# A change to a kernel

A Trainium2 kernel in raw Bass. Each change is traced through the code before it is run; then its result is given, and at the end why.

## The inputs

From the reference program:

~~~python
kernel_name = 'mk_gnn_ffn_d4_gnn_r32_3b1894'
~~~

The reference program's inputs, by name, type and shape:

~~~text
x: float32 [256, 768]
src: int32 [8192]
dst: int32 [8192]
edge_type_34: int32 [8192]
L0_gnn_W1: float32 [768, 6144]
L0_gnn_a_src1: float32 [8, 768]
L0_gnn_a_dst1: float32 [8, 768]
L0_gnn_b1: float32 [6144]
L0_gnn_W2: float32 [6144, 768]
L0_gnn_a_src2: float32 [1, 768]
L0_gnn_a_dst2: float32 [1, 768]
L0_gnn_b2: float32 [768]
L0_ffn_fc1_w: float32 [96, 768]
L0_ffn_fc1_b: float32 [96]
L0_ffn_fc2_w: float32 [768, 96]
L0_ffn_fc2_b: float32 [768]
L0_ffn_gate_pair: float32 [6, 2, 768]
L0_ffn_atom_in_w: float32 [5, 96, 768]
L0_ffn_atom_in_b: float32 [5, 96]
L0_ffn_atom_out_w: float32 [5, 768, 96]
L0_ffn_atom_out_b: float32 [5, 768]
L0_ffn_balance_bias: float32 [6, 2]
L1_gnn_W1: float32 [768, 6144]
L1_gnn_a_src1: float32 [8, 768]
L1_gnn_a_dst1: float32 [8, 768]
L1_gnn_b1: float32 [6144]
L1_gnn_W2: float32 [6144, 768]
L1_gnn_a_src2: float32 [1, 768]
L1_gnn_a_dst2: float32 [1, 768]
L1_gnn_b2: float32 [768]
L1_ffn_W1: float32 [512, 768]
L1_ffn_b1: float32 [512]
L1_ffn_W2: float32 [768, 512]
L1_ffn_b2: float32 [768]
L1_ffn_Wo: float32 [768, 768]
L1_ffn_bo: float32 [768]
L1_ffn_gamma: float32 [768]
L1_ffn_beta: float32 [768]
L2_gnn_W: float32 [768, 768]
L2_gnn_b: float32 [768]
L2_ffn_router_w: float32 [768, 8]
L2_ffn_router_b: float32 [8]
L2_ffn_w1: float32 [8, 768, 64]
L2_ffn_w2: float32 [8, 768, 64]
L2_ffn_w3: float32 [8, 64, 768]
L3_gnn_W_rel: float32 [34, 768, 768]
L3_gnn_W_root: float32 [768, 768]
L3_gnn_b_rgcn: float32 [768]
L3_gnn_W_gcn: float32 [768, 768]
L3_gnn_b_gcn: float32 [768]
L3_ffn_Wr: float32 [768, 8]
L3_ffn_br: float32 [8]
L3_ffn_W1: float32 [8, 768, 96]
L3_ffn_b1: float32 [8, 96]
L3_ffn_W2: float32 [8, 96, 768]
L3_ffn_b2: float32 [8, 768]
L3_ffn_ln_g: float32 [768]
L3_ffn_ln_b: float32 [768]
~~~

## The kernel

This version passes the check below. Parts that the changes do not touch are left out, as marked.

~~~python
from contextlib import ExitStack, contextmanager
import numpy as np
import concourse.bass as bass
from concourse import mybir
FP32 = mybir.dt.float32
BF16 = mybir.dt.bfloat16
FP32R = mybir.dt.float32r
INT32 = mybir.dt.int32
UINT32 = mybir.dt.uint32
ALU = mybir.AluOpType
ACT = mybir.ActivationFunctionType
AX = mybir.AxisListType
P = 128
N = 256
M = N // P
D = 768
K = D // P
E = 8192
ET = E // P
G = 4
RING = 3
HEADS = 8
REL = 34
HALF = D // 2
NONE = -1.0e30
LN_EPS = 1e-5
DUMP = REL * N * N
ROWS = REL * N + 2 * N
DUPLICATE = 256.0
EXACT = 4096.0
NCLS, ATOMS, FH = 6, 5, 96
INNER = 512
# ... lines 33 to 35 left out
    def __init__(self, eng, sem):
        self.eng, self.sem, self.base, self.n = eng, sem, 0, 0
    def __call__(self, ins):
        ins.then_inc(self.sem, 1)
        self.n += 1
        self.eng.wait_ge(self.sem, self.base + self.n)
    @contextmanager
    def loop(self, first, last, each):
        before = self.n
        with self.eng.Fori(first, last) as i:
            self.base, self.n = (i - first) * each + before, 0
            yield i
            assert self.n == each, self.n
        self.base, self.n = 0, before + (last - first) * each
def gnn_ffn_kernel(nc, t):
    ctx = ExitStack()
    with ctx:
        def sb(name, shape, dt=FP32):
            return ctx.enter_context(nc.sbuf_tensor(name, shape, dt))
        def sem(name):
            return ctx.enter_context(nc.semaphore(name))
# ... lines 57 to 82 left out
        tril = sb("tril", [P, P])
        zero = sb("zero", [P, 512], BF16)
        zrow = sb("zrow", [P, N])
        iota = sb("iota", [P, N], BF16)
# ... lines 87 to 145 left out
        def batches(buf, n):
            return buf[:, 0:RING * G * n // 2].bitcast(BF16).rearrange("p (a g n) -> p a g n", a=RING, g=G)
        all_src, all_dst = batches(spare, N + REL), batches(a_bc[:, :, :].rearrange("p a n -> p (a n)"), N)
        hrow = prob[0:FH + 1, 0, :]
        bank = [ctx.enter_context(nc.psum_tensor(f"bank{i}", [P, 512], FP32)) for i in range(8)]
        table = nc.dram_tensor("table", (ROWS, N), FP32, kind="Internal").ap()
        cells = table.rearrange("r (n o) -> (r n) o", o=1)
        key_rows = nc.dram_tensor("key_rows", (ET // G, G * P), FP32, kind="Internal").ap()
# ... lines 154 to 163 left out
        dve_step, pool_step, act_step = sem("dve_step"), sem("pool_step"), sem("act_step")
# ... lines 165 to 182 left out
        atoms_kept, atoms_t = sem("atoms_kept"), sem("atoms_t")
        g_mm, g_kept, g_high, g_low, g_out = [sem("gcn_" + s) for s in ("mm", "kept", "high", "low", "out")]
        rw_high, rw_low = sem("rw_high"), sem("rw_low")
        r_count, r_mm, r_high, r_low, r_out, r_acc = [sem("rel_" + s) for s in ("count", "mm", "high", "low", "out", "acc")]
        x_many, x_type, x_rows, x_ready = [sem(s) for s in ("x_many", "x_type", "x_rows", "x_ready")]
        w_gathered, ld_excess = [sem("w_gathered_0"), sem("w_gathered_1")], sem("ld_excess")
# ... lines 189 to 191 left out
        def nth(c):
            return c - 1 if c < C_GAT[1] else c - 3
        NTH_GAT = (0, 18)
        SHAPES = {C_FFN0: (P, (3, 3), (ATOMS + 1) * FH), C_FFN0 + 1: (FH + 1, (3, 3), D), C_FFN1: (P, (3, 3), INNER),
                  C_FFN1 + 1: (P, (3, 1), D), C_FFN2: (P, (3, 3), INNER), C_FFN2 + 1: (P, (3, 3), INNER),
                  C_FFN2 + 2: (P, (3, 1), D), C_FFN3 + 1: (HID3 + 1, (3, 3), D), C_FFN3 + 2: (HID3 + 1, (1, 1), D)}
        WHOLE = (P, (3, 3), D)
        def used(c):
            return c + 3
        NCONST = 8
        LD_MID = {1: 16 * 3, 2: 16 * 6, 3: 16 * 11}
        def row_tiles(dram, n):
            return dram.rearrange("(k p) n -> p k n", p=n)
        def flat(ap):
            return ap.rearrange("p a b -> p (a b)")
        NODE_BANKS = [[(3, 0, 512, 0), (5, 0, 256, 512)], [(6, 0, 512, 0), (7, 0, 256, 512)]]
        SUM_BANKS = [[(0, 0, 512, 0), (2, 0, 256, 512)], [(1, 0, 512, 0), (2, 256, 512, 512)]]
        TURNED = [(1, 2, 3), (2, 5, 4), (0, 1, 2), (2, 5, 4), (0, 1, 2), (0, 1, 2), (3, 4, 5), (4, 6, 7), (0, 1, 2)]
        SUMMED = [(0, SUM_BANKS[0][1]), (1, SUM_BANKS[1][1]), (0, SUM_BANKS[0][0]), (1, SUM_BANKS[1][0])]
        HT3 = [[flat(ap[0:HID3 + 1, 2 * j:2 * j + 2, :]) for ap in (hid_hi, hid_lo)] for j in range(3)] + \
              [[ap[0:HID3 + 1, 0, 0:512] for ap in (h_hi, h_lo)]]
        ZT = [flat(ap[0:FH + 1, 2:6, :])[:, 0:ATOMS * P] for ap in (hid_hi, hid_lo)]
        REL_C = [aT_hi, aT_lo]
        REL_BANKS = [[(0, 0, 512, 0), (2, 0, 256, 512)], [(1, 0, 512, 0), (6, 0, 256, 512)]]
        REL_T = [(hid_hi, hid_lo), (xT_hi, xT_lo)]
# ... lines 217 to 232 left out
            def load_chunk(c, dram):
                load(nth(c), dram, SHAPES.get(c, WHOLE))
            def load_key(b):
                sp.wait_ge(b_same, b)
                sp.dma_start(flat(key_row[:, :, :]), key_rows[bass.ds(b, 1), :].rearrange("a n -> (a n)").partition_broadcast(P)).then_inc(ld_key, 16)
            def gat(layer):
                w1, w2, n0 = t[f"L{layer}_gnn_W1"], t[f"L{layer}_gnn_W2"], NTH_GAT[layer]
                load(n0 + 1, w1[:, 0:D])
                if layer == 0:
                    sp.wait_ge(zeroed, 1)
                    sp.dma_start(table.rearrange("(p t) n -> p t n", p=P),
                                 zrow[:, :].unsqueeze(1).to_broadcast([P, ROWS // P, N])).then_inc(cleared, 16)
                with sp.Fori(0, HEADS - 1) as h:
                    load(h * 2 + (n0 + 2), w1[:, bass.ds((h + 1) * D, D)])
                    load(h * 2 + (n0 + 3), w2[bass.ds(h * D, D), :])
                    load_key(h + (HEADS * layer + 1))
                load(n0 + 2 * HEADS, w2[(HEADS - 1) * D:HEADS * D, :])
# ... lines 250 to 270 left out
                sp.dma_start(t["out"][m * P:(m + 1) * P, :], x_sb[:, m, :]).then_inc(stored, 16)
            sp.wait_ge(stored, 16 * M)
        @block.gpsimd
        def _(pool):
            step = Steps(pool, pool_step)
            pool.memset(zrow[:, :], 0.0).then_inc(zeroed, 1)
            pool.memset(ones[:, :], 1.0).then_inc(consts, 1)
            pool.memset(zero[:, :], 0.0).then_inc(consts, 1)
            pool.memset(hat[:, :], 1.0).then_inc(w_used, 2)
            pool.memset(first[:, :], 0.0).then_inc(b_taken, 1)
            for p in range(2):
                pool.memset(small[:, p:p + 1], 0.0).then_inc(w_high[p], 1)
                pool.memset(small[:, 2 + p:3 + p], 0.0).then_inc(w_low[p], 1)
            step(pool.memset(ident[:, :], 0.0))
            step(pool.memset(tril[:, :], DUPLICATE + 1.0))
            pool.affine_select(out=ident[:, :], in_=ident[:, :], compare_op=ALU.not_equal, fill=1.0, base=0,
                               pattern=[[-1, P]], channel_multiplier=1).then_inc(consts, 1)
            pool.affine_select(out=tril[:, :], in_=tril[:, :], compare_op=ALU.is_gt, fill=1.0, base=0,
                               pattern=[[-1, P]], channel_multiplier=1).then_inc(consts, 1)
            pool.iota(iota[:, :], pattern=[[1, N]], base=0, channel_multiplier=0,
                      allow_small_or_imprecise_dtypes=True).then_inc(consts, 1)
            pool.iota(pcol[:, :], pattern=[[0, 1]], base=DUMP, channel_multiplier=1,
                      allow_small_or_imprecise_dtypes=True).then_inc(consts, 1)
            pool.iota(widx[:, :], pattern=[[P, K]], base=0, channel_multiplier=1,
                      allow_small_or_imprecise_dtypes=True).then_inc(consts, 1)
            pool.iota(iota8[:, :], pattern=[[1, 8]], base=-8, channel_multiplier=0,
                      allow_small_or_imprecise_dtypes=True).then_inc(consts, 1)
            def index(b):
                pool.wait_ge(e_added, b * (16 * G) + 16)
                pool.wait_ge(b_first, b + 1)
                pool.tensor_tensor(value[:, :], first[:, :], ones[:, 0:G], ALU.mult)
                step(pool.tensor_tensor(row_f[:, :], spill[:, bass.ds(b * G, G)], again[:, :], ALU.mult))
                pool.sem_inc(b_taken, 1)
                step(pool.tensor_tensor(row_f[:, :], row_f[:, :], key[:, bass.ds(b * G, G)], ALU.add))
                pool.sem_inc(b_turn, 1)
                step(pool.tensor_copy(row_i[:, :], row_f[:, :]))
            def add(b, g):
                pool.wait_ge(e_added, b * (16 * G) + (16 * g + 16))
                pool.sem_inc(b_turn, 1)
                pool.indirect_dma_start(
                    out=cells, out_offset=bass.IndirectOffsetOnAxis(ap=row_i[:, g:g + 1], axis=0),
                    in_=value[:, g:g + 1], in_offset=None, compute_op=ALU.add).then_inc(e_added, 16)
            def batch(b):
                index(b)
                for g in range(G):
                    add(b, g)
            pool.wait_ge(consts, NCONST)
            step(pool.tensor_copy(dump_i[:, :], pcol[:, :]))
            pool.wait_ge(cleared, 16)
            pool.indirect_dma_start(
                out=cells, out_offset=bass.IndirectOffsetOnAxis(ap=dump_i[:, :], axis=0),
                in_=zrow[:, 0:1], in_offset=None, compute_op=ALU.add).then_inc(e_added, 16)
            with step.loop(0, ET // G, 3) as b:
                batch(b)
            pool.wait_ge(x_rows, 1)
            pool.tensor_copy(xrow_i[:, :], xrow_f[:, :]).then_inc(x_ready, 1)
            pool.wait_ge(x_ready, 1)
            n = nth(C_REL + REL)
            for p in range(2):
                pool.wait_ge(w_high[p], n)
                pool.wait_ge(w_low[p], n)
                for k in range(3):
                    pool.indirect_dma_start(
                        out=w_in[:, p, k, :], out_offset=None, in_=t["L3_gnn_W_rel"],
                        in_offset=bass.IndirectOffsetOnAxis(ap=xrow_i[:, 3 * p + k:3 * p + k + 1], axis=0)).then_inc(w_gathered[p], 16)
                if p == 0:
                    pool.wait_ge(e_added, 16 * ET + 16)
                    pool.wait_ge(r_count, REL - 1)
                    for m in range(M):
                        pool.indirect_dma_start(
                            out=ct[:, 0, m, :], out_offset=None, in_=table,
                            in_offset=bass.IndirectOffsetOnAxis(ap=xrow_i[:, K + m:K + m + 1], axis=0)).then_inc(ld_excess, 16)
        @block.tensor
        def _(pe):
            def mm(out, lhsT, rhs, start=True, stop=True, **kw):
                return pe.matmul(out, lhsT, rhs, start=start, stop=stop, **kw)
            def mm3(outs, lhsT, start, stop, **kw):
                for a in range(2):
                    for out, rhs in outs:
                        for b in range(2 - a):
                            last = mm(out, lhsT[a], rhs[b], start and a + b == 0, stop and a == 1, **kw)
                return last
            def part(hi, lo, *idx):
                return hi[idx], lo[idx]
            def weights(n):
                for p in range(2):
                    pe.wait_ge(w_low[p], n + 1)
            def chunk(c):
                weights(nth(c))
            def seed(banks):
                for b in banks:
                    last = mm(bank[b][:, :], zero[:, 0:P], zero[:, :], True, False, skip_group_check=True)
                return last
            def transposed(i):
                for m in range(M):
                    pe.wait_ge(ln_xn, 2 * i + m + 1)
                    for j in range(3):
                        for k in (2 * j, 2 * j + 1):
                            last = pe.transpose(bank[TURNED[i][j]][:, (k % 2) * N + m * P:(k % 2) * N + (m + 1) * P],
                                                xn[:, m, k * P:(k + 1) * P], ident[:, :])
                        if m == M - 1:
                            last.then_inc(ln_t, 1)
            def pair(mark, before, k):
                if k % 2 == 0:
                    pe.wait_ge(mark, before + k // 2 + 1)
            def nodes(m, banks, lhs, rhs, mark=None, before=0):
                n = len(lhs)
                for k in range(n):
                    if mark is not None:
                        pair(mark, before, k)
                    last = mm3([(bank[b][:, c0:c1], rhs(k, o, o + c1 - c0)) for (b, c0, c1, o) in banks[m]],
                               lhs[k], k == 0, k == n - 1)
                return last
            def add(m, lhs, rhs, end=False, mark=None, before=0):
                n = len(lhs)
                for k in range(n):
                    if mark is not None:
                        pair(mark, before, k)
                    last = mm3([(bank[b][:, c0:c1], rhs(k, o, o + c1 - c0)) for (b, c0, c1, o) in SUM_BANKS[m]],
                               lhs[k], False, end and k == n - 1, skip_group_check=True)
                return last
            def node_tile(hi, lo, m, ks):
                return [(hi[:, k, m * P:(m + 1) * P], lo[:, k, m * P:(m + 1) * P]) for k in range(ks)]
            def of_w(half, rows_=P):
                return lambda k, c0, c1: (w_hi[0:rows_, half, k, c0:c1], w_lo[0:rows_, half, k, c0:c1])
            def of_h(sm, c0, c1):
                return h_hi[:, sm, c0:c1], h_lo[:, sm, c0:c1]
            def spread(u):
                pe.wait_ge(scored, u + 1)
                for m in range(M):
                    last = mm(bank[7][:, m * P:(m + 1) * P], scal[:, m:m + 1].to_broadcast([P, P]), ident[:, :])
                last.then_inc(src_row, 1)
            def turn(u):
                pe.wait_ge(normed, u + 1)
                for sm in range(M):
                    for m in range(M):
                        last = pe.transpose(bank[7][:, sm * N + m * P:sm * N + (m + 1) * P], alpha[:, m, sm * P:(sm + 1) * P], ident[:, :])
                last.then_inc(aT_mm, 1)
            def parts_kept(u):
                pe.wait_ge(aT_low, u + 1)
                pe.wait_ge(h_low, u * 2 + 2)
            def gat(layer, between=lambda: None):
                c0, n0, b0 = C_GAT[layer], NTH_GAT[layer], layer * HEADS
                def up(h, n, first=False):
                    for m, banks in ((0, (5, 6)), (1, (3, 4))):
                        if not first:
                            pe.wait_ge(z_kept, (h + HEADS * layer) * 3 + (-2 if m == 0 else 0))
                        if m == 1 and first:
                            between()
                        for k in range(K):
                            if m == 0 and k % 3 == 0:
                                pe.wait_ge(w_low[k // 3], n + 1)
                            if m == 0 and first:
                                pair(ln_low, 6 * layer, k)
                            last = mm3([(bank[banks[j]][:, 0:HALF], part(w_hi, w_lo, slice(0, P), 0, k, slice(j * HALF, (j + 1) * HALF)))
                                        for j in range(2)],
                                       part(xT_hi, xT_lo, slice(0, P), k, slice(m * P, (m + 1) * P)), k == 0, k == K - 1)
                        last.then_inc(*((h_mm, 1) if m == 0 else (w_used, 2 if first else 1)))
                def down(h, n, i0, i1):
                    for i in range(i0, i1):
                        m, k = i // K, i % K
                        if m == 0 and k % 2 == 0:
                            pe.wait_ge(hid_low, (h + HEADS * layer) * 3 + (k // 2 + 1))
                        if m == 0 and k % 3 == 0:
                            pe.wait_ge(w_low[k // 3], n + 1)
                        last = mm3([(bank[b][:, c0_:c1], of_w(1)(k, o, o + c1 - c0_)) for (b, c0_, c1, o) in SUM_BANKS[m]],
                                   part(hid_hi, hid_lo, slice(0, P), k, slice(m * P, (m + 1) * P)), False,
                                   False, skip_group_check=True)
                    if i1 == M * K:
                        last.then_inc(w_used, 1)
                def down_last(h, n):
                    for j in range(3):
                        pe.wait_ge(hid_low, (h + HEADS * layer) * 3 + j + 1)
                    weights(n)
                    for m, (b, c0_, c1, o) in SUMMED:
                        for k in range(K):
                            last = mm3([(bank[b][:, c0_:c1], of_w(1)(k, o, o + c1 - c0_))],
                                       part(hid_hi, hid_lo, slice(0, P), k, slice(m * P, (m + 1) * P)), False,
                                       k == K - 1, skip_group_check=True)
                        if b == 1:
                            last.then_inc(w_used, 2)
                        elif (b, m) != (2, 0):
                            last.then_inc(sum_mm, 1)
                def attend(h):
                    for j, b in enumerate((5, 3, 4)):
                        for k in (2 * j, 2 * j + 1):
                            for sm in range(M):
                                last = mm3([(bank[b][:, (k % 2) * N:(k % 2 + 1) * N], part(aT_hi, aT_lo, slice(0, P), sm))],
                                           of_h(sm, k * P, (k + 1) * P), sm == 0, sm == M - 1)
                        last.then_inc(att_mm, 1)
                up(0, n0 + 1, True)
                if layer == 0:
                    pe.wait_ge(e_mask, 1)
                seed((0, 1, 2))
                spread(9 * layer)
                turn(9 * layer)
                parts_kept(9 * layer)
                attend(0)
                with pe.Fori(1, HEADS) as h:
                    up(h, h * 2 + n0)
                    down(h - 1, h * 2 + (n0 + 1), 0, 3)
                    spread(h + 9 * layer)
                    down(h - 1, h * 2 + (n0 + 1), 3, 8)
                    turn(h + 9 * layer)
                    down(h - 1, h * 2 + (n0 + 1), 8, M * K)
                    parts_kept(h + 9 * layer)
                    attend(h)
                down_last(HEADS - 1, n0 + 2 * HEADS)
                spread(HEADS + 9 * layer)
                pe.wait_ge(h_high, (HEADS + 9 * layer) * 4 + 4)
                turn(HEADS + 9 * layer)
                parts_kept(HEADS + 9 * layer)
                for m in range(M):
                    nodes(m, NODE_BANKS, [part(aT_hi, aT_lo, slice(0, P), sm, slice(m * P, (m + 1) * P)) for sm in range(M)],
                          of_h).then_inc(att2_mm, 1)
            pe.wait_ge(consts, NCONST)
            seed((0,)).then_inc(e_used, RING)
            transposed(0)
            def count():
                pe.wait_ge(key_made, 1)
                pe.transpose(bank[7][0:ET, 0:P], key[:, :], ident[:, :]).then_inc(key_turned, 1)
                seed((1,))
                def count_batch(b, a):
                    pe.wait_ge(e_hot, b + 1)
                    for g in range(G):
                        for m in range(M):
                            last = mm(bank[m][:, 0:N + REL], all_dst[:, a, g, m * P:(m + 1) * P], all_src[:, a, g, :],
                                      False, False, skip_group_check=True)
                    last.then_inc(e_used, 1)
                with pe.Fori(0, ET // G // RING) as i:
                    for a in range(RING):
                        count_batch(i * RING + a, a)
                for a in range(ET // G % RING):
                    count_batch(ET // G // RING * RING + a, a)
                for m in range(M):
                    last = mm(bank[m][:, :], zero[:, 0:P], zero[:, :], False, True, skip_group_check=True)
                last.then_inc(e_cnt, 1)
            gat(0, count)
            transposed(1)
            chunk(C_FFN0)
            for k in range(K):
                pair(ln_low, 3, k)
                last = mm3([(bank[3][0:NCLS, 0:ATOMS * FH], of_w(0)(k, FH, (ATOMS + 1) * FH))],
                           part(xT_hi, xT_lo, slice(0, P), k, slice(0, NCLS)), k == 0, k == K - 1)
            last.then_inc(f_mm[0], 1)
            for k in range(K):
                last = mm3([(bank[4][0:FH, 0:N], part(xT_hi, xT_lo, slice(0, P), k))], of_w(0)(k, 0, FH), k == 0, k == K - 1)
            last.then_inc(w_used, 1)
            pe.wait_ge(atoms_kept, 1)
            for a in range(ATOMS):
                last = pe.transpose(bank[2][0:FH, a * NCLS:(a + 1) * NCLS], atoms[:, a * FH:(a + 1) * FH], ident[0:NCLS, 0:NCLS])
            last.then_inc(atoms_t, 1)
            for sm in range(M):
                for m in range(M):
                    last = pe.transpose(bank[7][:, sm * N + m * P:sm * N + (m + 1) * P], cnt[:, 0, m, sm * P:(sm + 1) * P], ident[:, :])
            last.then_inc(e_cntT, 1)
            pe.wait_ge(f_dve[0], 3)
            mm(bank[5][0:FH + 1, 0:2 * NCLS], ones[0:NCLS, 0:FH + 1], flat(wdiag[:, :, :])).then_inc(f_mm[0], 1)
            pe.wait_ge(f_dve[0], 7)
            chunk(C_FFN0 + 1)
            hid0 = [part(hid_hi, hid_lo, slice(0, FH + 1), 0, slice(m * P, (m + 1) * P)) for m in range(M)]
            nodes(0, NODE_BANKS, [hid0[0]] + [(ZT[0][:, d * P:(d + 1) * P], ZT[1][:, d * P:(d + 1) * P]) for d in range(ATOMS)],
                  of_w(1, FH + 1)).then_inc(f_mm[0], 1)
            pe.wait_ge(e_cntT_low, 1)
            nodes(1, NODE_BANKS, [hid0[1]], of_w(1, FH + 1)).then_inc(w_used, 1)
            transposed(2)
            gat(1)
            transposed(3)
            def columns(count, half, hi, lo, ks, first_bank, marks, mark, before):
                for c in range(count):
                    for k in range(ks):
                        if c == 0:
                            pair(mark, before, k)
                        last = mm3([(bank[first_bank + c // 2][:, (c % 2) * N:(c % 2 + 1) * N], part(hi, lo, slice(0, P), k))],
                                   of_w(half)(k, c * P, (c + 1) * P), k == 0, k == ks - 1)
                    if c % 2:
                        last.then_inc(marks[c // 2], 1)
            chunk(C_FFN1)
            columns(INNER // P, 0, xT_hi, xT_lo, K, 3, (f_mm[1], w_used), ln_low, 9)
            chunk(C_FFN1 + 1)
            columns(K, 1, hid_hi, hid_lo, INNER // P, 5, (f_mm[1], f_mm[1], w_used), f_dve[1], 0)
            chunk(C_FFN1 + 2)
            nodes(0, NODE_BANKS, node_tile(xT_hi, xT_lo, 0, K), of_w(0), f_dve[1], 2).then_inc(f_mm[1], 1)
            nodes(1, NODE_BANKS, node_tile(xT_hi, xT_lo, 1, K), of_w(0)).then_inc(w_used, 1)
            def gcn(s, half, c):
                chunk(c)
                nodes(0, NODE_BANKS, node_tile(xT_hi, xT_lo, 0, K), of_w(half), ln_low, 12 + 9 * s).then_inc(g_mm, 1)
                nodes(1, NODE_BANKS, node_tile(xT_hi, xT_lo, 1, K), of_w(half)).then_inc(w_used, 1)
                pe.wait_ge(e_cntT_low, 1)
                pe.wait_ge(g_low, 2 * s + 2)
                for m in range(M):
                    nodes(m, NODE_BANKS, [part(cntT_hi, cntT_lo, slice(0, P), sm, slice(m * P, (m + 1) * P)) for sm in range(M)],
                          of_h).then_inc(g_out, 1)
            def router(s):
                pe.wait_ge(rw_low, s - 1)
                for m in range(M):
                    for k in range(K):
                        if m == 0:
                            pair(ln_low, 15 + 9 * (s - 2), k)
                        last = mm3([(bank[6][:, m * 8:(m + 1) * 8], part(rw_hi, rw_lo, slice(0, P), slice(k * 8, (k + 1) * 8)))],
                                   part(xT_hi, xT_lo, slice(0, P), k, slice(m * P, (m + 1) * P)), k == 0, k == K - 1)
                last.then_inc(f_mm[s], 1)
            transposed(4)
            gcn(0, 1, C_GCN2)
            transposed(5)
            router(2)
            for half, banks in ((0, (3, 4)), (1, (5, 7))):
                chunk(C_FFN2 + half)
                for m, b in enumerate(banks):
                    for k in range(K):
                        last = mm3([(bank[b][:, :], of_w(half)(k, 0, INNER))], part(xT_hi, xT_lo, slice(0, P), k, slice(m * P, (m + 1) * P)),
                                   k == 0, k == K - 1)
                last.then_inc(w_used, 1)
            pe.wait_ge(x_many, 1)
            mm(bank[1][:, 0:2], ones[:, :], many[:, 0:2]).then_inc(x_type, 1)
            pe.wait_ge(f_dve[2], 2)
            for j in range(2):
                for k in (2 * j, 2 * j + 1):
                    for m in range(M):
                        last = pe.transpose(bank[3 + j][:, (k % 2) * N + m * P:(k % 2) * N + (m + 1) * P],
                                            flat(neg_b[:, 2 * m:2 * m + 2, :])[:, k * P:(k + 1) * P], ident[:, :])
                last.then_inc(f_mm[2], 1)
            chunk(C_FFN2 + 2)
            nodes(0, NODE_BANKS, node_tile(hid_hi, hid_lo, 0, INNER // P), of_w(0), f_dve[2], 2).then_inc(f_mm[2], 1)
            nodes(1, NODE_BANKS, node_tile(hid_hi, hid_lo, 1, INNER // P), of_w(0)).then_inc(w_used, 1)
            transposed(6)
            def product(m, lhs, half, mark=None, before=0):
                for k in range(K):
                    if mark is not None:
                        pair(mark, before, k)
                    last = mm3([(bank[b][:, c0:c1], of_w(half)(k, o, o + c1 - c0)) for (b, c0, c1, o) in REL_BANKS[m]],
                               lhs[k], k == 0, k == K - 1)
                return last
            chunk(C_ROOT)
            pe.wait_ge(x_rows, 1)
            product(0, node_tile(xT_hi, xT_lo, 0, K), 1, ln_low, 18).then_inc(r_out, 1)
            product(1, node_tile(xT_hi, xT_lo, 1, K), 1).then_inc(w_used, 1)
            def mean(r, half):
                pe.wait_ge(r_count, r + 1)
                for j in range(3):
                    for k in (2 * j, 2 * j + 1):
                        for sm in range(M):
                            for b, h in enumerate(of_h(sm, k * P, (k + 1) * P)):
                                last = mm(bank[3 + j][:, (k % 2) * N:(k % 2 + 1) * N], h, REL_C[half][:, sm, :],
                                          sm + b == 0, sm + b == 2)
                    last.then_inc(r_mm, 1)
            def excess():
                pe.wait_ge(r_count, REL + 1)
                for j in range(3):
                    for k in (2 * j, 2 * j + 1):
                        for sm in range(M):
                            for b, h in enumerate(of_h(sm, k * P, (k + 1) * P)):
                                last = mm(bank[3 + j][:, (k % 2) * P:(k % 2 + 1) * P], h, REL_C[0][:, sm, 0:P],
                                          sm + b == 0, sm + b == 2)
                    last.then_inc(r_mm, 1)
            def relation(r, half, following):
                pe.wait_ge(r_low, r * 3 + 3)
                weights(r + nth(C_REL))
                pe.wait_ge(r_acc, r * 2 + 1)
                product(0, node_tile(*REL_T[half], 0, K), half).then_inc(r_out, 1)
                following()
                pe.wait_ge(r_acc, r * 2 + 2)
                product(1, node_tile(*REL_T[half], 1, K), half).then_inc(w_used, 1)
            pe.wait_ge(x_low, 1)
            mean(0, 0)
            with pe.Fori(0, REL // 2 - 1) as i:
                relation(i * 2, 0, lambda: mean(i * 2 + 1, 1))
                relation(i * 2 + 1, 1, lambda: mean(i * 2 + 2, 0))
            relation(REL - 2, 0, lambda: mean(REL - 1, 1))
            relation(REL - 1, 1, excess)
            pe.wait_ge(r_low, REL * 3 + 3)
            weights(REL + nth(C_REL))
            pe.wait_ge(r_acc, REL * 2 + 1)
            product(0, node_tile(*REL_T[0], 0, K), 0).then_inc(w_used, 1)
            transposed(7)
            gcn(1, 1, C_GCN3)
            transposed(8)
            router(3)
            chunk(C_FFN3)
            nodes(0, NODE_BANKS, node_tile(xT_hi, xT_lo, 0, K), of_w(0)).then_inc(f_mm[3], 1)
            pe.wait_ge(f_dve[3], 1)
            nodes(1, NODE_BANKS, node_tile(xT_hi, xT_lo, 1, K), of_w(0)).then_inc(w_used, 1)
            pe.wait_ge(f_dve[3], 3)
            for j in range(4):
                for e in (2 * j, 2 * j + 1):
                    for m in range(M):
                        last = pe.transpose(bank[3 + j][0:HID3 + 1, (e % 2) * N + m * P:(e % 2) * N + (m + 1) * P],
                                            ge[:, m, e, :], ident[:, :])
                last.then_inc(f_mm[3], 1)
            pe.wait_ge(f_dve[3], 7)
            chunk(C_FFN3 + 1)
            chunk(C_FFN3 + 2)
            for m in range(M):
                last = nodes(m, NODE_BANKS, [[ap[:, (e % 2) * N + m * P:(e % 2) * N + (m + 1) * P] for ap in HT3[e // 2]] for e in range(EXP3)],
                             lambda e, a, b: of_w(1 - e // K, HID3 + 1)(e if e < K else (e - K) * 3, a, b))
                last.then_inc(w_used, 1)
        @block.scalar
        def _(act):
            act.dma_start(bias_bc[:, :], t["L0_gnn_b2"].partition_broadcast(P)).then_inc(ld_bias, 16)
            act.dma_start(b1c[:, 0, :], t["L0_gnn_b1"]).then_inc(ld_const, 16)
            act.dma_start(b1c[:, 1, :], t["L1_gnn_b1"]).then_inc(ld_const, 16)
            act.dma_start(bb[:, :], t["L0_ffn_balance_bias"]).then_inc(ld_const, 16)
            act.dma_start(sbias[0:FH, 0:ATOMS + 1], t["ffn0_bias"]).then_inc(ld_const, 16)
            act.dma_start(sbias[:, 6:10], t["L1_ffn_b1"]).then_inc(ld_const, 16)
            act.dma_start(sbias[:, 10:16], t["L1_ffn_b2"]).then_inc(ld_const, 16)
            def row_bc(out, dram, mark):
                act.dma_start(out, dram.partition_broadcast(P)).then_inc(mark, 16)
            def load_heads(layer, h):
                for j, a in enumerate(("a_src1", "a_dst1")):
                    row_bc(a_bc[:, j, :], t[f"L{layer}_gnn_{a}"][bass.ds(h, 1), :].rearrange("a n -> (a n)"), ld_a)
            def load_last(layer):
                for j, a in enumerate(("a_src2", "a_dst2")):
                    row_bc(a_bc[:, j, :], t[f"L{layer}_gnn_{a}"][0, :], ld_a)
            def keep(out, ps, mark, func=ACT.Copy, **kw):
                act.activation(out, ps, func, **kw).then_inc(mark, 1)
            odd_rows = [0, 0]
            def high(n, free, half, shape=WHOLE, parts=(0, 1), loaded=None):
                rows_, tiles, cols = shape
                act.wait_ge(w_used, free)
                for p in parts:
                    act.wait_ge(w_full[p], (n if loaded is None else loaded) * 16)
                    if rows_ % 16:
                        odd_rows[p] += 16
                        act.wait_ge(w_row[p], odd_rows[p])
                    keep(w_hi[0:rows_, half, 3 * p:3 * p + tiles[p], 0:cols], w_in[0:rows_, p, 0:tiles[p], 0:cols], w_high[p])
            def high_chunk(c):
                high(nth(c), used(c - 2), c % 2, SHAPES.get(c, WHOLE), loaded=nth(c) - (1 if c > C_REL + REL else 0))
            deviations = [0]
            def deviation(*tiles):
                for m in tiles:
                    deviations[0] += 1
                    act.wait_ge(ln_var, deviations[0])
                    keep(std[:, m:m + 1], mv[:, m, 1:2], ln_std, ACT.Sqrt, bias=LN_EPS)
            def transposed(i):
                for j in range(3):
                    act.wait_ge(ln_t, 3 * i + j + 1)
                    keep(flat(xT_hi[:, 2 * j:2 * j + 2, :]), bank[TURNED[i][j]][:, :], ln_high)
            def attend(u, ahead):
                act.wait_ge(masked, u + 1)
                for m in range(M):
                    keep(prob[:, m, :], leaky[:, m, :], exped, ACT.Exp, bias=small[:, m:m + 1])
                ahead()
                act.wait_ge(aT_mm, u + 1)
                keep(flat(aT_hi[:, :, :]), bank[7][:, :], aT_high)
            def gat(layer, after):
                c0, n0, b0 = C_GAT[layer], NTH_GAT[layer], layer * HEADS
                def head(h, ahead, first_head=False, last_head=False):
                    u = h + 9 * layer
                    for m, banks in ((0, (5, 6)), (1, (3, 4))):
                        if m == 0:
                            act.wait_ge(h_mm, h + (HEADS * layer + 1))
                        else:
                            act.wait_ge(w_used, h * 2 + used(c0))
                        for out, mark in ((h_sb, h_kept), (h_hi, h_high)):
                            for j in range(2):
                                keep(out[:, m, j * HALF:(j + 1) * HALF], bank[banks[j]][:, 0:HALF], mark)
                    if not last_head:
                        high(h * 2 + (n0 + 2), h * 2 + (c0 + 3), 0, parts=(0,))
                    attend(u, ahead)
                    if not last_head:
                        high(h * 2 + (n0 + 2), h * 2 + (c0 + 3), 0, parts=(1,))
                    n2 = n0 + 2 * HEADS if last_head else h * 2 + (n0 + 3)
                    if last_head:
                        high(n2, h * 2 + (c0 + 4), 1)
                    a = (h + HEADS * layer) * 3
                    for j, b in enumerate((5, 3, 4)):
                        act.wait_ge(att_mm, a + (j + 1))
                        for k in (2 * j, 2 * j + 1):
                            last = act.activation(z_b[:, k, :], bank[b][:, (k % 2) * N:(k % 2 + 1) * N], ACT.Identity,
                                                  bias=b1_head[:, k:k + 1])
                        last.then_inc(z_kept, 1)
                    for j in range(3):
                        act.wait_ge(z_neg, a + (j + 1))
                        keep(neg_b[:, 2 * j:2 * j + 2, :], neg_b[:, 2 * j:2 * j + 2, :], z_exp, ACT.Exp)
                    for j in range(3):
                        act.wait_ge(elu, a + (j + 1))
                        keep(hid_hi[:, 2 * j:2 * j + 2, :], neg_b[:, 2 * j:2 * j + 2, :], hid_high)
                    if not last_head:
                        high(n2, h * 2 + (c0 + 4), 1)
                head(0, lambda: load_heads(layer, 1), first_head=True)
                with act.Fori(1, HEADS - 1) as h:
                    head(h, lambda: load_heads(layer, h + 1))
                head(HEADS - 1, lambda: load_last(layer), last_head=True)
                high(nth(c0 + 18), c0 + 17, 0, SHAPES.get(c0 + 18, WHOLE))
                for i, (m, (b, c0_, c1, o)) in enumerate(SUMMED):
                    act.wait_ge(*((w_used, used(c0 + 17)) if b == 1 else (sum_mm, 2 * layer + max(i, 1))))
                    for out, mark in ((h_sb, h_kept), (h_hi, h_high)):
                        keep(out[:, m, o:o + c1 - c0_], bank[b][:, c0_:c1], mark)
                attend(HEADS + 9 * layer, after)
                high_chunk(c0 + 19)
# ... lines 761 to 822 left out
            def gcn(s, c):
                act.wait_ge(e_dinv, 1)
                for m in range(M):
                    act.wait_ge(*((g_mm, s + 1) if m == 0 else (w_used, used(c))))
                    for out, mark in ((h_sb, g_kept), (h_hi, g_high)):
                        for (b, c0, c1, o) in NODE_BANKS[m]:
                            keep(out[:, m, o:o + c1 - c0], bank[b][:, c0:c1], mark, scale=dinv[:, m:m + 1])
# ... lines 830 to 858 left out
            def load_counts(r, half):
                act.dma_start(ct[:, half, :, :], table[bass.ds(r * N, N), :].rearrange("(m p) n -> p m n", p=P))\
                   .then_inc(ld_ct[half], 16)
            load_counts(0, 0)
            load_counts(1, 1)
            def round_means(r, half, more):
                if more:
                    act.wait_ge(r_count, r + 1)
                    load_counts(r + 2, half)
                high(r + nth(C_REL), r + used(C_REL - 2), half)
                for j in range(3):
                    act.wait_ge(r_mm, r * 3 + (j + 1))
                    keep(flat(REL_T[half][0][:, 2 * j:2 * j + 2, :]), bank[3 + j][:, :], r_high)
            with act.Fori(0, REL // 2 - 1) as i:
                for half in range(2):
                    round_means(i * 2 + half, half, True)
            for r in (REL - 2, REL - 1):
                round_means(r, r % 2, False)
            for p in range(2):
                act.wait_ge(w_gathered[p], 48)
# ... lines 879 to 906 left out
        def _(dve):
            step = Steps(dve, dve_step)
            add_, mul, mx = ALU.add, ALU.mult, ALU.max
            def tt(out, a, b, op):
                return dve.tensor_tensor(out, a, b, op)
            def ts(out, a, s1, op0, s2=None, op1=None):
                return dve.tensor_scalar(out, a, s1, s2, op0, op1) if op1 is not None else dve.tensor_scalar(out, a, s1, None, op0)
            def dot(out, a, b, acc, op0=mul, op1=add_):
                return dve.tensor_tensor_reduce(out=out, in0=a, in1=b, scale=1.0, scalar=0.0, op0=op0, op1=op1, accum_out=acc)
            def low_of(out, whole, high_, mark):
                tt(out, whole, high_.bitcast(FP32), ALU.subtract).then_inc(mark, 1)
            def low(n, half, shape=WHOLE, parts=(0, 1)):
                rows_, tiles, cols = shape
                for p in parts:
                    dve.wait_ge(w_high[p], n + 1)
                    low_of(w_lo[0:rows_, half, 3 * p:3 * p + tiles[p], 0:cols], w_in[0:rows_, p, 0:tiles[p], 0:cols],
                           w_hi[0:rows_, half, 3 * p:3 * p + tiles[p], 0:cols], w_low[p])
            def low_chunk(c, parts=(0, 1)):
                low(nth(c), c % 2, SHAPES.get(c, WHOLE), parts)
            moments_taken = [0]
            def moments(buf, m):
                for j in range(2):
                    last = dve.bn_stats(stats[:, m, j, :], buf[:, m, j * HALF:(j + 1) * HALF])
                step(last)
                dve.bn_aggr(mv[:, m, :], flat(stats[:, m, :, :])).then_inc(ln_var, 1)
                moments_taken[0] += 1
                dve.wait_ge(ln_std, moments_taken[0])
                step(dve.reciprocal(rstd[:, m:m + 1], std[:, m:m + 1]))
# ... lines 935 to 946 left out
            def normalise(m):
                moments(x_sb, m)
                ts(xn[:, m, :], x_sb[:, m, :], mv[:, m, 0:1], ALU.subtract, rstd[:, m:m + 1], mul).then_inc(ln_xn, 1)
            def transposed(i):
                for j in range(3):
                    dve.wait_ge(ln_high, 3 * i + j + 1)
                    low_of(flat(xT_lo[:, 2 * j:2 * j + 2, :]), bank[TURNED[i][j]][:, :], flat(xT_hi[:, 2 * j:2 * j + 2, :]), ln_low)
            def turned(i, bias=None):
                dve.wait_ge(ln_xn, 2 * i + 2)
                transposed(i)
                if bias is not None:
                    dve.wait_ge(ld_bias, 16 * (bias + 1))
                    for m in range(M):
                        last = tt(x_sb[:, m, :], x_sb[:, m, :], bias_bc[:, :], add_)
                    step(last)
            def scores(u, layer, ahead, together=False):
                dve.wait_ge(ld_a, u * 32 + 32)
                def h_parts(m):
                    dve.wait_ge(h_high, u * 4 + (m + 3 if together else 2 * m + 2))
                    low_of(h_lo[:, m, :], h_sb[:, m, :], h_hi[:, m, :], h_low)
# ... lines 967 to 979 left out
                step(dve.scalar_tensor_tensor(flat(leaky[:, :, :]), flat(score[:, :, :]), 0.2, flat(score[:, :, :]), mul, mx))
                dve.tensor_reduce(small[:, 0:M], leaky[:, :, :], AX.X, mx, negate=True).then_inc(masked, 1)
                h_parts(1)
                for m in range(M):
# ... lines 984 to 1006 left out
            def gat(layer):
                c0, n0 = C_GAT[layer], NTH_GAT[layer]
                step(ts(flat(mask[:, :, :]), flat(cnt[:, layer, :, :]), 0.0, ALU.is_equal, NONE, mul))
                def head(h, first_head=False, last_head=False):
                    b = h + HEADS * layer
                    step(dve.tensor_copy(b1_head[:, :], b1c[:, layer, bass.ds(h * K, K)]))
                    scores(h + 9 * layer, layer, lambda: None if last_head else low(h * 2 + (n0 + 2), 0, parts=(0,)))
                    if last_head:
                        low(n0 + 2 * HEADS, 1)
                    else:
                        low(h * 2 + (n0 + 2), 0, parts=(1,))
                    a = (h + HEADS * layer) * 3
                    for j in range(3):
                        dve.wait_ge(z_kept, a + (j + 1))
                        ts(flat(neg_b[:, 2 * j:2 * j + 2, :]), flat(z_b[:, 2 * j:2 * j + 2, :]), 0.0, ALU.min).then_inc(z_neg, 1)
                    for j in range(3):
                        dve.wait_ge(z_exp, a + (j + 1))
                        dve.scalar_tensor_tensor(flat(neg_b[:, 2 * j:2 * j + 2, :]), flat(neg_b[:, 2 * j:2 * j + 2, :]), -1.0,
                                                 flat(z_b[:, 2 * j:2 * j + 2, :]), add_, mx).then_inc(elu, 1)
                    if not last_head:
                        batch_firsts(b)
                    for j in range(3):
                        dve.wait_ge(hid_high, a + (j + 1))
                        low_of(hid_lo[:, 2 * j:2 * j + 2, :], neg_b[:, 2 * j:2 * j + 2, :], hid_hi[:, 2 * j:2 * j + 2, :], hid_low)
                    if last_head:
                        batch_firsts(b)
                    else:
                        low(h * 2 + (n0 + 3), 1)
                head(0, first_head=True)
                with step.loop(1, HEADS - 1, 9 + layer) as h:
                    head(h)
                head(HEADS - 1, last_head=True)
                low_chunk(c0 + 18)
                scores(HEADS + 9 * layer, layer, lambda: None, together=True)
                low_chunk(c0 + 19, parts=(0,))
                def stream(m):
                    dve.wait_ge(att2_mm, 2 * layer + m + 1)
                    return to_stream(m)
                both(stream)
            def to_stream(m):
                for (b, c0, c1, o) in NODE_BANKS[m]:
                    last = tt(x_sb[:, m, o:o + c1 - c0], x_sb[:, m, o:o + c1 - c0], bank[b][:, c0:c1], add_)
                return last
# ... lines 1050 to 1138 left out
            def ffn0_out(m):
                dve.wait_ge(*((f_mm[0], 3) if m == 0 else (w_used, used(C_FFN0 + 1))))
                return to_stream(m)
# ... lines 1142 to 1144 left out
            def plus_beta():
                for m in range(M):
                    last = tt(x_sb[:, m, :], x_sb[:, m, :], beta_bc[:, :], add_)
                step(last)
# ... lines 1149 to 1182 left out
            for m in range(M):
                dve.wait_ge(*((f_mm[1], 4) if m == 0 else (w_used, used(C_FFN1 + 2))))
                step(affine_out(m, True))
                normalise(m)
            def gcn_low(s):
                for m in range(M):
                    dve.wait_ge(g_kept, 4 * s + 2 * m + 2)
                    dve.wait_ge(g_high, 4 * s + 2 * m + 2)
                    low_of(h_lo[:, m, :], h_sb[:, m, :], h_hi[:, m, :], g_low)
                dve.wait_ge(rw_high, s + 1)
                low_of(rw_lo[:, :], rw[:, :], rw_hi[:, :], rw_low)
            def gcn_out(s):
                def stream(m):
                    dve.wait_ge(g_out, 2 * s + m + 1)
                    for (b, c0, c1, o) in NODE_BANKS[m]:
                        xs = x_sb[:, m, o:o + c1 - c0]
                        last = dve.scalar_tensor_tensor(xs, bank[b][:, c0:c1], dinv[:, m:m + 1], xs, mul, add_)
                    return last
                both(stream)
# ... lines 1202 to 1206 left out
            def bc(ap):
                return ap.to_broadcast([P, M, 8])
            i8 = iota8[:, :].unsqueeze(1).to_broadcast([P, M, 8])
            def first_max(p, o):
                step(dve.tensor_reduce(lg[:, o, :, 0], lg[:, p, :, :], AX.X, mx))
                step(tt(lg[:, o + 1, :, :], lg[:, p, :, :], bc(lg[:, o, :, 0:1]), ALU.is_equal))
                step(tt(lg[:, o + 1, :, :], lg[:, o + 1, :, :], i8, mul))
                step(dve.tensor_reduce(lg[:, o + 2, :, 0], lg[:, o + 1, :, :], AX.X, ALU.min))
                step(tt(lg[:, o + 3, :, :], i8, bc(lg[:, o + 2, :, 0:1]), ALU.is_equal))
# ... lines 1216 to 1254 left out
            def counts(half, landed):
                dve.wait_ge(ld_ct[half], landed)
                ts(flat(REL_C[half][:, :, :]), flat(ct[:, half, :, :]), EXACT, ALU.min).then_inc(r_count, 1)
            def excess(landed):
                dve.wait_ge(ld_excess, landed)
                step(ts(flat(prob[:, :, :]), flat(ct[:, 0, :, :]), -EXACT, add_, 0.0, mx))
                tt(REL_C[0][:, :, 0:P], prob[:, :, 0:P], prob[:, :, P:N], add_).then_inc(r_count, 1)
            def summed(u, m):
                dve.wait_ge(*((r_out, u + 1) if m == 0 else (w_used, u + used(C_ROOT))))
            def root(m):
                summed(0, m)
                for (b, c0, c1, o) in REL_BANKS[m]:
                    last = tt(xn[:, m, o:o + c1 - c0], bank[b][:, c0:c1], hbias_bc[:, o:o + c1 - c0], add_)
                last.then_inc(r_acc, 1)
            def weighted(m, banks, weight):
                for (b, c0, c1, o) in banks:
                    xs = xn[:, m, o:o + c1 - c0]
                    last = dve.scalar_tensor_tensor(xs, bank[b][:, c0:c1], weight, xs, mul, add_)
                return last
            def accumulate(r, m):
                summed(r + 1, m)
                weighted(m, REL_BANKS[m], rinv[:, m, bass.ds(r, 1)]).then_inc(r_acc, 1)
            def mean_low(r, half):
                for j in range(3):
                    dve.wait_ge(r_high, r * 3 + (j + 1))
                    low_of(flat(REL_T[half][1][:, 2 * j:2 * j + 2, :]), bank[3 + j][:, :],
                           flat(REL_T[half][0][:, 2 * j:2 * j + 2, :]), r_low)
# ... lines 1282 to 1348 left out
            for m in range(M):
                dve.wait_ge(w_used, used(C_FFN3 + 1 + m))
                affine_out(m, False).then_inc(out_ready, 1)
                dve.wait_ge(out_ready, m + 1)
def kernel(**inputs):
# ... lines 1354 to 1357 left out
    def put(name, v):
        arrays[name] = np.ascontiguousarray(v)
# ... lines 1360 to 1385 left out
    put("ffn3_out", np.concatenate([a["L3_ffn_W2"], a["L3_ffn_b2"][:, None, :]], 1).reshape(-1, D))
    nc = bacc.Bacc("TRN2", target_bir_lowering=False, num_devices=1)
    t = {}
    for name, v in arrays.items():
        t[name] = nc.dram_tensor(name, v.shape, mybir.dt.from_np(v.dtype), kind="ExternalInput").ap()
    t["out"] = nc.dram_tensor("out", (N, D), FP32, kind="ExternalOutput").ap()
# ... lines 1392 to 1395 left out
~~~

## The check

Each version is built for the chip and then run in the instruction-level simulator with its race detector on. The run must end, and the outputs must be finite and agree with the reference within bounds. A version can fail by a data race, a semaphore race, a deadlock, NaN or inf, wrong values, a read of memory that it has not written, or a refusal by the build. The simulator fills memory that was never written with NaN and refuses most reads of bytes that still belong to an earlier tile. The race detector takes semaphore waits and drains, with what follows from them, as order. Queue order serves between TensorE's matmuls and transposes, except in the row-tile case below; on another engine it does not order a compute instruction's write after an earlier compute instruction's read, whatever the distance. It also counts as data races, when nothing orders them, two engines on one PSUM bank and 32-partition quadrant, reads included; two matmuls from different row tiles of one tiling mode into one bank and quadrant; and two Pool instructions in which different Q7 cores both read or both write the same 16 partitions, the cores being counted from each operand's start partition. A wait on an engine's compute instruction covers its earlier compute instructions. Most reads of SBUF or PSUM bytes last written under another tensor's name are refused, padding included.

## Change 1, to the kernel above

~~~diff
--- before.py
+++ after.py
@@ -361,8 +361,12 @@
                 for b in banks:
                     last = mm(bank[b][:, :], zero[:, 0:P], zero[:, :], True, False, skip_group_check=True)
                 return last
-            def transposed(i):
-                for m in range(M):
+            def idle(b, n):
+                for _ in range(n):
+                    mm(bank[b][:, :], zero[:, 0:P], zero[:, :])
+            def transposed(i, b=4, n=(0, 0)):
+                for m in range(M):
+                    idle(b, n[m])
                     pe.wait_ge(ln_xn, 2 * i + m + 1)
                     for j in range(3):
                         for k in (2 * j, 2 * j + 1):
@@ -439,6 +443,8 @@
                     if i1 == M * K:
                         last.then_inc(w_used, 1)
                 def down_last(h, n):
+                    for _ in range(26):
+                        mm(bank[1][:, :], zero[:, 0:P], zero[:, :], False, False, skip_group_check=True)
                     for j in range(3):
                         pe.wait_ge(hid_low, (h + HEADS * layer) * 3 + j + 1)
                     weights(n)
@@ -463,7 +469,9 @@
                     pe.wait_ge(e_mask, 1)
                 seed((0, 1, 2))
                 spread(9 * layer)
+                seed((0,) * 22)
                 turn(9 * layer)
+                seed((0,) * 5)
                 parts_kept(9 * layer)
                 attend(0)
                 with pe.Fori(1, HEADS) as h:
@@ -476,7 +484,9 @@
                     parts_kept(h + 9 * layer)
                     attend(h)
                 down_last(HEADS - 1, n0 + 2 * HEADS)
+                idle(4, 4)
                 spread(HEADS + 9 * layer)
+                idle(4, 20)
                 pe.wait_ge(h_high, (HEADS + 9 * layer) * 4 + 4)
                 turn(HEADS + 9 * layer)
                 parts_kept(HEADS + 9 * layer)
@@ -486,6 +496,7 @@
             pe.wait_ge(consts, NCONST)
             seed((0,)).then_inc(e_used, RING)
             transposed(0)
+            seed((0,) * 12)
             def count():
                 pe.wait_ge(key_made, 1)
                 pe.transpose(bank[7][0:ET, 0:P], key[:, :], ident[:, :]).then_inc(key_turned, 1)
@@ -506,7 +517,7 @@
                     last = mm(bank[m][:, :], zero[:, 0:P], zero[:, :], False, True, skip_group_check=True)
                 last.then_inc(e_cnt, 1)
             gat(0, count)
-            transposed(1)
+            transposed(1, n=(11, 0))
             chunk(C_FFN0)
             for k in range(K):
                 pair(ln_low, 3, k)
@@ -526,6 +537,7 @@
             last.then_inc(e_cntT, 1)
             pe.wait_ge(f_dve[0], 3)
             mm(bank[5][0:FH + 1, 0:2 * NCLS], ones[0:NCLS, 0:FH + 1], flat(wdiag[:, :, :])).then_inc(f_mm[0], 1)
+            idle(0, 19)
             pe.wait_ge(f_dve[0], 7)
             chunk(C_FFN0 + 1)
             hid0 = [part(hid_hi, hid_lo, slice(0, FH + 1), 0, slice(m * P, (m + 1) * P)) for m in range(M)]
@@ -533,9 +545,9 @@
                   of_w(1, FH + 1)).then_inc(f_mm[0], 1)
             pe.wait_ge(e_cntT_low, 1)
             nodes(1, NODE_BANKS, [hid0[1]], of_w(1, FH + 1)).then_inc(w_used, 1)
-            transposed(2)
+            transposed(2, n=(16, 0))
             gat(1)
-            transposed(3)
+            transposed(3, n=(11, 0))
             def columns(count, half, hi, lo, ks, first_bank, marks, mark, before):
                 for c in range(count):
                     for k in range(ks):
@@ -556,6 +568,7 @@
                 chunk(c)
                 nodes(0, NODE_BANKS, node_tile(xT_hi, xT_lo, 0, K), of_w(half), ln_low, 12 + 9 * s).then_inc(g_mm, 1)
                 nodes(1, NODE_BANKS, node_tile(xT_hi, xT_lo, 1, K), of_w(half)).then_inc(w_used, 1)
+                idle(4, 8)
                 pe.wait_ge(e_cntT_low, 1)
                 pe.wait_ge(g_low, 2 * s + 2)
                 for m in range(M):
@@ -570,9 +583,9 @@
                         last = mm3([(bank[6][:, m * 8:(m + 1) * 8], part(rw_hi, rw_lo, slice(0, P), slice(k * 8, (k + 1) * 8)))],
                                    part(xT_hi, xT_lo, slice(0, P), k, slice(m * P, (m + 1) * P)), k == 0, k == K - 1)
                 last.then_inc(f_mm[s], 1)
-            transposed(4)
+            transposed(4, n=(22, 21))
             gcn(0, 1, C_GCN2)
-            transposed(5)
+            transposed(5, n=(12, 0))
             router(2)
             for half, banks in ((0, (3, 4)), (1, (5, 7))):
                 chunk(C_FFN2 + half)
@@ -583,6 +596,7 @@
                 last.then_inc(w_used, 1)
             pe.wait_ge(x_many, 1)
             mm(bank[1][:, 0:2], ones[:, :], many[:, 0:2]).then_inc(x_type, 1)
+            idle(0, 6)
             pe.wait_ge(f_dve[2], 2)
             for j in range(2):
                 for k in (2 * j, 2 * j + 1):
@@ -593,7 +607,7 @@
             chunk(C_FFN2 + 2)
             nodes(0, NODE_BANKS, node_tile(hid_hi, hid_lo, 0, INNER // P), of_w(0), f_dve[2], 2).then_inc(f_mm[2], 1)
             nodes(1, NODE_BANKS, node_tile(hid_hi, hid_lo, 1, INNER // P), of_w(0)).then_inc(w_used, 1)
-            transposed(6)
+            transposed(6, 0, (9, 5))
             def product(m, lhs, half, mark=None, before=0):
                 for k in range(K):
                     if mark is not None:
@@ -633,6 +647,7 @@
                 product(1, node_tile(*REL_T[half], 1, K), half).then_inc(w_used, 1)
             pe.wait_ge(x_low, 1)
             mean(0, 0)
+            idle(7, 7)
             with pe.Fori(0, REL // 2 - 1) as i:
                 relation(i * 2, 0, lambda: mean(i * 2 + 1, 1))
                 relation(i * 2 + 1, 1, lambda: mean(i * 2 + 2, 0))
@@ -644,12 +659,13 @@
             product(0, node_tile(*REL_T[0], 0, K), 0).then_inc(w_used, 1)
             transposed(7)
             gcn(1, 1, C_GCN3)
-            transposed(8)
+            transposed(8, n=(25, 0))
             router(3)
             chunk(C_FFN3)
             nodes(0, NODE_BANKS, node_tile(xT_hi, xT_lo, 0, K), of_w(0)).then_inc(f_mm[3], 1)
             pe.wait_ge(f_dve[3], 1)
             nodes(1, NODE_BANKS, node_tile(xT_hi, xT_lo, 1, K), of_w(0)).then_inc(w_used, 1)
+            idle(4, 16)
             pe.wait_ge(f_dve[3], 3)
             for j in range(4):
                 for e in (2 * j, 2 * j + 1):
~~~

### Trace

1. The hunks, in order.
   - New `idle(b, n)`: n bf16 matmuls of `zero` by `zero` over all of bank b, start and stop both True, no semaphore. `transposed(i, b=4, n=(0, 0))` calls it before each `ln_xn` wait.
   - `down_last`: 26 zero matmuls into bank 1, start False.
   - `gat`: `seed((0,) * 22)` after the first `spread`, `seed((0,) * 5)` after the first `turn`; `idle(4, 4)` and `idle(4, 20)` around the last `spread`.
   - After `transposed(0)`: `seed((0,) * 12)`.
   - `transposed(1)`, `(2)`, `(3)`, `(4)`, `(5)`, `(8)` idle on bank 4; `transposed(6)` idles on bank 0.
   - FFN0: `idle(0, 19)`. `gcn`: `idle(4, 8)`. FFN2: `idle(0, 6)`. After `mean(0, 0)`: `idle(7, 7)`. FFN3: `idle(4, 16)`.

2. Operand legality. `zero` is `[P, 512]` BF16, memset by Pool. PE runs `pe.wait_ge(consts, NCONST)` before its first instruction, so every read comes after the write. The output is 512 fp32 columns, one 2 KiB bank, which is the limit the Trainium skill states for a matmul. K is 128, so these use the full row tile.

3. Do the new matmuls disturb a semaphore? None carries `then_inc`, and each waited count (`w_used`, `h_mm`, `sum_mm`, `ln_t`) still hangs on its old instruction. In `transposed`, `last` is reassigned by the transposes, and `idle` returns nothing. No wait is added, moved or removed, so no new cycle of waits can form.

4. `seed((0,) * 12)`. Bank 0 was seeded just before `transposed(0)`, whose banks are `TURNED[0] = (1, 2, 3)`. `count` runs later, in `gat(0)`, between the two halves of `up`, and adds into bank 0 with start False. The re-seed overwrites zeros with zeros before any count, and leaves the written bits set over the whole bank. Counts start from zero as before.

5. `seed` of 22 and 5 in `gat`. Could they erase a sum? They follow `seed((0, 1, 2))` and precede `with pe.Fori(1, HEADS)`, where `down` first adds into bank 0. `spread` and `turn` write bank 7. In layer 0 the count readers end at the `e_mask` wait, which stands before the first seed. In layer 1 bank 0's readers are those of `TURNED[2] = (0, 1, 2)`, and `up(..., True)` has waited `pair(ln_low, 6, k)` to 9. Bank 0 holds only zeros when re-seeded.

6. The 26 matmuls in `down_last`. Bank 1 holds the running sum of `SUM_BANKS[1][0]` over seven heads. Start False keeps the written bits, set on all 512 columns by `seed`, so each adds exact zero. Nobody reads bank 1 until the `w_used` increment of 2 after its last group. The sum stands unchanged.

7. Bank 4 in `gat`'s tail. The suspicion: does ScalarE still read it when `idle(4, 4)` writes? The last `attend` puts j = 2 there, and ScalarE copies it to `z_b` and then raises `z_kept`. `down_last` waits `hid_low` to a + 3, reached through `z_kept`, `z_neg`, `z_exp`, `elu`, `hid_high`. The earlier h copies of bank 4 precede that on ScalarE. So the bank is free at `idle(4, 4)`, at `idle(4, 20)`, and at `transposed(1)` and `transposed(3)`; the closing `nodes` calls use banks 3, 5, 6 and 7.

8. `idle(0, 19)` in FFN0. Bank 0 last held the m = 0 sum, copied by ScalarE into `h_sb` and `h_hi`. PE waited `h_high` to (8 + 0)·4 + 4 = 36, the fourth increment of u = 8, and each `h_sb` copy precedes its `h_hi` copy on that engine. The preceding K = 6 matmul goes to bank 5, and its operands start at partition 0 like those of `zero`, so different row tiles do not meet. `transposed(2)` writes bank 0 next without reading it.

9. `transposed(2, n=(16, 0))` on bank 4. Bank 4 held FFN0's hidden columns `[0:FH, 0:N]`. Its reading lines are left out. The printed `pe.wait_ge(f_dve[0], 7)` precedes the use of `hid0`, both parts, by PE; those parts can only come from that bank, so its readers stand before the wait. Bank 4 also served `TURNED[1] = (2, 5, 4)`, waited by `pair(ln_low, 3, k)` to 6.

10. `transposed(4, n=(22, 21))`. `columns` left FFN1's hidden columns in banks 3 and 4; the second `columns` waits `f_dve[1]` to 1 and 2 before it uses the parts made from them. `TURNED[4]` is (0, 1, 2), so the 21 matmuls between the m = 0 and m = 1 transposes spare the half-filled banks. A clear in bank 4 reaches bank 4 only.

11. `gcn`'s `idle(4, 8)`. For s = 0, nothing unread is in bank 4. For s = 1, `TURNED[7] = (4, 6, 7)` put k = 0, 1 in bank 4. `nodes(0, ..., ln_low, 21)` waits 22, 23 and 24, all three of transpose 7, before the idles. `NODE_BANKS` omits bank 4, so the `g_mm` results are untouched.

12. `transposed(5, n=(12, 0))`: transposes into (0, 1, 2), idles in 4. Then `idle(0, 6)`: bank 0's readers are those of transpose 5, waited in `router(2)` by `pair(ln_low, 15, k)` to 18. The `x_type` result is in bank 1, not 0.

13. `transposed(6, 0, (9, 5))`. `TURNED[6]` is (3, 4, 5). The default bank 4 would have been overwritten between m = 0 and m = 1; the call passes bank 0, last touched by `idle(0, 6)`. Root's product enters bank 0 later with its own start.

14. `idle(7, 7)`. Bank 7 last held FFN2's m = 1 output, columns 0 to 255. The lines that take FFN2's output into `x_sb` are left out, but `x_sb` must take that output before the normalised m = 1 tile exists, and PE waited `ln_xn` to 14 in `transposed(6)`. `mean` uses banks 3 to 5 and the relation sums 0, 1, 2 and 6, so no live data is in bank 7.

15. `transposed(8, n=(25, 0))`: bank 4 was cleared of readers in step 11, and `TURNED[8]` is (0, 1, 2). FFN3's `idle(4, 16)`: its `nodes` results sit in 3, 5, 6, 7; bank 4 is next written by the `ge` transposes after `f_dve[3]` reaches 3.

16. Group check: `idle` passes no `skip_group_check`. Is a group open there? Banks 4 and 7 end each group with stop. Bank 0's sum ends with stop at k == K − 1 in `down_last`, and `transposed(2)` already begins unskipped groups in it from the same state.

17. Weighing. No added write meets an unread result, no accumulator changes, no semaphore moves. The riskiest new access is `idle(4, 16)` in `transposed(2)`, closed by `pe.wait_ge(f_dve[0], 7)`, with its readers unprinted; `idle(7, 7)` is second, closed by the `ln_xn` wait. The forecast is a pass.

Verdict before the run: it passes the check (chance of passing: 93 in 100).

### Result

The version passed the check. It also gave the right result on a Trainium2 chip.

## Why change 1 passed

A near version failed with a data race:

~~~text
PsumBankConflict: PSUM bank conflict (core 0): PE WRITE(bank1) and the earlier DVE READ(bank1) both use PSUM bank 1, partitions 0-31, and nothing orders them: the earlier instruction is DVE instruction #1205 and engine PE is only synchronized with DVE instructions through #1202.
Prior Instruction I-5641 : DVE TensorCopy wait:S[x_type]>=1 out=[dt.float32@rstar_set:[[2, 128], [1, 2]]] in=[dt.float32@bank1_set:[[512, 128], [1, 2]]]  update:S[dve_step]++1
[cut]
~~~

From that version to this one:

~~~diff
--- before.py
+++ after.py
@@ -597,5 +597,5 @@
             pe.wait_ge(x_many, 1)
             mm(bank[1][:, 0:2], ones[:, :], many[:, 0:2]).then_inc(x_type, 1)
-            idle(1, 6)
+            idle(0, 6)
             pe.wait_ge(f_dve[2], 2)
             for j in range(2):
@@ -608,5 +608,5 @@
             nodes(0, NODE_BANKS, node_tile(hid_hi, hid_lo, 0, INNER // P), of_w(0), f_dve[2], 2).then_inc(f_mm[2], 1)
             nodes(1, NODE_BANKS, node_tile(hid_hi, hid_lo, 1, INNER // P), of_w(0)).then_inc(w_used, 1)
-            transposed(6, 1, (9, 5))
+            transposed(6, 0, (9, 5))
             def product(m, lhs, half, mark=None, before=0):
                 for k in range(K):
~~~

The place most easily broken is the gap after `mm(bank[1][:, 0:2], ones[:, :], many[:, 0:2]).then_inc(x_type, 1)`. VectorE copies `bank1` columns 0 to 1 into `rstar` after `x_type` reaches 1, and PE has passed no wait that covers this copy when it reaches the first nine added matmuls of `transposed(6)`. `idle(0, 6)` and `transposed(6, 0, (9, 5))` keep the added matmuls out of bank 1.

Bank 0 is free there. Its last readers are those of `transposed(5)`, and `router(2)` has waited `pair(ln_low, 15, k)` up to 18.

The near version had `idle(1, 6)` and `transposed(6, 1, (9, 5))`. Its message sets a PE write of bank 1 against that TensorCopy, #1205, with PE synchronized only through #1202. The write is the first added matmul of `transposed(6, 1, (9, 5))`, although the printed part of the message does not name the PE instruction: only the `nodes(0, ...)` call with `f_dve[2], 2`, after the `idle(1, 6)` matmuls, has synchronized PE through #1202. The `transposed(6, 1, ...)` calls alone were not run.

The deciding rule comes from the check and the message: two engines on one PSUM bank and quadrant need order, reads included. The Trainium skill's PSUM page says such a collision raises a hardware error on the chip. The kernel before the change also reads bank 1 here. Its next bank 1 write, root's `product(1, ...)`, stands after `pe.wait_ge(x_rows, 1)` and `transposed(6)`.

The trace in hindsight. The forecast was right. Steps 12 and 13 decided it: step 12 clears bank 0 by `ln_low` 18 and notes that the `x_type` result is "in bank 1, not 0". Step 12 does not name the VectorE read that makes bank 1 dangerous; the near version's message does. Step 13 clears `transposed(6, 0, (9, 5))` likewise.

Recounted: 9 in step 5, 36 in step 8, 18 in step 12, 14 in step 14.

Steps 5 (the `e_mask` readers), 9, 10 and 14 rested on left-out reader lines. The pass settles for the simulator that the new writes to banks 0, 4 and 7 are ordered after those readers. The right result on the chip is reported separately.

To carry over. When filler matmuls are added on TensorE, list the last reader of the bank they write, and check that a wait already passed on TensorE covers that read, above all right after a matmul whose result another engine is about to read.
